# A change to a kernel

A Trainium2 kernel in Tile for eight cores. Each change is traced through the code before it is run; then its result is given, and at the end why.

## The inputs

From the reference program:

~~~python
kernel_name = 'mk_seq_postln_d2_jaxref_r8_f10104'
~~~

The reference program's inputs, by name, type and shape, before any split over the cores:

~~~text
L0_attn_hidden_states: bfloat16 [2, 1024, 256]
L0_attn_Wqkv_w: bfloat16 [4096, 256]
L0_attn_Wqkv_b: bfloat16 [4096]
L0_attn_lambda_q1: bfloat16 [128]
L0_attn_lambda_k1: bfloat16 [128]
L0_attn_lambda_q2: bfloat16 [128]
L0_attn_lambda_k2: bfloat16 [128]
L0_attn_subln_w: bfloat16 [256]
L0_attn_out_w: bfloat16 [256, 2048]
L0_attn_out_b: bfloat16 [256]
L0_ffn_W1: bfloat16 [1024, 256]
L0_ffn_W2: bfloat16 [256, 1024]
L0_ffn_W3: bfloat16 [1024, 256]
L1_attn_Wq: bfloat16 [256, 256]
L1_attn_bq: bfloat16 [256]
L1_attn_Wk: bfloat16 [256, 256]
L1_attn_bk: bfloat16 [256]
L1_attn_Wv: bfloat16 [256, 256]
L1_attn_bv: bfloat16 [256]
L1_attn_Wo: bfloat16 [256, 256]
L1_attn_bo: bfloat16 [256]
L1_ffn_w12: bfloat16 [8, 256, 256]
L1_ffn_w3: bfloat16 [8, 256, 128]
L1_ffn_router_w: bfloat16 [8, 256]
L1_ffn_expert_bias: bfloat16 [8]
L1_ffn_sw1: bfloat16 [1024, 256]
L1_ffn_sw2: bfloat16 [1024, 256]
L1_ffn_sw3: bfloat16 [256, 1024]
~~~

## The kernel

This version passes the check below. Parts that the changes do not touch are left out, as marked.

~~~python
import math
import numpy as np
import concourse.bass as bass
from concourse import mybir
from concourse.libnrt import (
    PhysicalAddress,
    get_dma_mask_from_physical,
    logical_to_physical_core_id,
)
BF = mybir.dt.bfloat16
HF = mybir.dt.float16
F32 = mybir.dt.float32
# ... lines 13 to 15 left out
POOL = mybir.EngineType.Pool
# ... lines 17 to 55 left out
def kernel(tc, ins, outs):
# ... lines 57 to 90 left out
        for ht in range(4):
# ... lines 92 to 106 left out
    with ExitStack() as es:
        wp = es.enter_context(tc.sbuf_pool(name="wp", bufs=1))
        sm = es.enter_context(tc.sbuf_pool(name="sm", bufs=3))
        wk = es.enter_context(tc.sbuf_pool(name="wk", bufs=2))
        l0_stack = ExitStack()
        l0 = l0_stack.enter_context(tc.sbuf_pool(name="l0", bufs=1))
        l0_psum = ExitStack()
        pS = es.enter_context(tc.psum_pool(name="pS", bufs=2))
        pO = l0_psum.enter_context(tc.psum_pool(name="pO", bufs=3))
        pX = l0_psum.enter_context(tc.psum_pool(name="pX", bufs=1))
        def S_tile():
            return pS.tile([128, 2, 512], F32, name="ps_s", tag="s")
        pool = {}
        def O_tile():
            return pool["o"].tile([128, 512], F32, name="ps_o", tag="o")
        pool["o"], pool["x"] = pO, pX
        T = nc.sync.dma_start_transpose
        wq = ins["L0_attn_Wqkv_w"]
        xT = [l0.tile([128, 2, 512], BF, name=f"xT{t}") for t in range(2)]
        wkT = l0.tile([128, 2, 256], BF, name="wkT")
        wqT = l0.tile([128, 2, 512], BF, name="wqT")
        wvT = l0.tile([128, 2, 256], BF, name="wvT")
        outwT = l0.tile([128, 4, 256], BF, name="outwT")
        w1T = wp.tile([128, 2, 1024], BF, name="w1T")
        w3T = wp.tile([128, 2, 1024], BF, name="w3T")
        w2T = l0.tile([128, 8, 256], BF, name="w2T")
        sw1T = wp.tile([128, 2, 1024], BF, name="sw1T")
        sw2T = wp.tile([128, 2, 1024], BF, name="sw2T")
        sw3T = wp.tile([128, 8, 256], BF, name="sw3T")
        w12T = wp.tile([128, 2, 2048], BF, name="w12T")
        we3T = wp.tile([128, 1, 2048], BF, name="we3T")
# ... lines 138 to 161 left out
        ident, m0, hadt = (ct[:, 128 * i : 128 * i + 128] for i in range(3))
# ... lines 163 to 172 left out
        outb = wp.tile([128, 256], BF, name="outb")
        G(out=outb[:], in_=ins["L0_attn_out_b"][:].partition_broadcast(128))
        cl = wp.tile([128, 384 + 1024 + 12], HF, name="cl")
        G(out=cl[:], in_=d_late[:, :])
        cd = wp.tile([128, 1376], HF, name="cd")
        G(cd[:], d_dyn[bass.ds(g_po * 128, 128), :])
        wqr = wp.tile([128, 2, 256], BF, name="wqr")
        wkr = wp.tile([128, 2, 256], BF, name="wkr")
        wvr = wp.tile([128, 2, 256], BF, name="wvr")
        wor = wp.tile([128, 2, 256], BF, name="wor")
        for f, t_, n in ((G, wqr, "Wq"), (G, wkr, "Wk"), (D, wvr, "Wv"), (D, wor, "Wo")):
            f(out=t_[:], in_=ins["L1_attn_" + n][:, :].rearrange("(a p) n -> p a n", p=128))
        bqk = wp.tile([128, 6], BF, name="bqk")
        for i, n in enumerate(("bq", "bk", "bv")):
            D(out=bqk[:, 2 * i : 2 * i + 2], in_=ins["L1_attn_" + n][:].rearrange("(a p) -> p a", p=128))
        bo = wp.tile([128, 256], BF, name="bo")
        D(out=bo[:], in_=ins["L1_attn_bo"][:].partition_broadcast(128))
        rwT = wp.tile([128, 2, 8], BF, name="rwT")
        for a in range(2):
# ... lines 192 to 201 stand in the diff
        nhalf = wp.tile([128, 1], F32, name="nhalf")
        nc.vector.memset(nhalf[:], -0.5)
        epst = wp.tile([128, 1], F32, name="epst")
# ... lines 205 to 207 left out
        def rsqrt_eps(var, eps, mul=1.0):
            v = sm.tile([128, 1], F32, name="rs_v")
            nc.vector.tensor_scalar(out=v[:], in0=var, scalar1=16.0 * mul, scalar2=16.0 * eps, op0=ALU.mult, op1=ALU.add)
            v4 = sm.tile([128, 1], F32, name="rs_v4")
            nc.vector.tensor_scalar(out=v4[:], in0=var, scalar1=4.0 * mul, scalar2=4.0 * eps, op0=ALU.mult, op1=ALU.add)
# ... lines 213 to 216 left out
            nc.vector.tensor_scalar(out=y[:].bitcast(I32), in0=y[:].bitcast(I32), scalar1=0x5F3759E0, scalar2=None, op0=ALU.add)
            for w in (v, v4):
                q = sm.tile([128, 1], F32, name="rs_q")
                nc.vector.scalar_tensor_tensor(out=q[:], in0=y[:], scalar=w[:], in1=y[:], op0=ALU.mult, op1=ALU.mult)
# ... lines 221 to 224 left out
        def layernorm(dst, ps, mul=1.0, on_pool=True):
            st = sm.tile([128, 6], F32, name="ln_st")
            nc.vector.bn_stats(out=st[:], in_=ps)
            mv = sm.tile([128, 2], F32, name="ln_mv")
            nc.vector.bn_aggr(out=mv[:], in_=st[:])
            eps = EPS / mul**2
            if on_pool:
                v = sm.tile([128, 1], F32, name="ln_v")
                nc.vector.tensor_scalar(out=v[:], in0=mv[:, 1:2], scalar1=eps, scalar2=None, op0=ALU.add)
                rs = sm.tile([128, 1], F32, name="ln_rs")
                nc.gpsimd.tensor_tensor(out=rs[:], in0=v[:], in1=nhalf[:], op=ALU.pow)
            else:
                rs = rsqrt_eps(mv[:, 1:2], eps)
            nc.vector.tensor_scalar(out=dst, in0=ps, scalar1=mv[:, 0:1], scalar2=rs[:], op0=ALU.subtract, op1=ALU.mult)
        def transposed(src, dst):
            tp = pool["x"].tile([128, 2, 128], HF, name="tp", tag="x")
# ... lines 241 to 260 stand in the diff
        qkvbf = wp.tile([128, 6], F32, name="qkvbf")
        nc.vector.tensor_copy(qkvbf[:], qkvb[:])
        qT = [l0.tile([128, 4, 512], BF, name=f"qT{t}") for t in range(2)]
        kT = [l0.tile([128, 2, 512], BF, name=f"kT{t}") for t in range(2)]
        va = [l0.tile([128, 4, 258], BF, name=f"va{t}") for t in range(2)]
        for t in range(2):
            nc.vector.memset(va[t][:, :, 256:258], 1.0)
        def evac(dst, src, bcol, on_act):
            if on_act:
                nc.scalar.activation(dst, src, AF.Identity, bias=qkvbf[:, bcol : bcol + 1])
            else:
                nc.vector.tensor_scalar(out=dst, in0=src, scalar1=qkvbf[:, bcol : bcol + 1], scalar2=None, op0=ALU.add)
        def proj_k(qb):
            ps = S_tile()
# ... lines 275 to 280 stand in the diff
            ps = S_tile()
            for m in range(2):
                h = 2 * hp + m
                for a in range(2):
                    nc.tensor.matmul(
                        ps[:, m, :],
                        lhsT=wqT[:, a, 128 * h : 128 * h + 128],
                        rhs=xT[qb][:, a, :].rearrange("p (i j c) -> p i c j", i=4, c=4),
# ... lines 289 to 303 stand in the diff
                    in1=vb[:].unsqueeze(1).broadcast_to([128, 2, 256]),
                    op=ALU.add,
# ... lines 306 to 313 stand in the diff
                ps = S_tile()
                for m in range(2):
                    nc.tensor.matmul(
                        ps[:, m, c0:512],
                        lhsT=kT[kt // 4][:, m, 128 * (kt % 4) : 128 * (kt % 4) + 128],
                        rhs=qT[qb][:, 2 * hp + m, c0:512],
                        start=True,
# ... lines 321 to 326 stand in the diff
                        in0=pt[:, :, c0 : c0 + 128],
                        in1=m0.unsqueeze(1).broadcast_to([128, 2, 128]),
                        op=ALU.mult,
                    )
# ... lines 331 to 338 stand in the diff
                om = O_tile()
                o.append(om)
                for kt in range(i + 1):
                    nc.tensor.matmul(
                        om[:, 0:257],
                        lhsT=pts[qb, hp, kt][:, m, col : col + 128],
                        rhs=va[kt // 4][:, kt % 4, 0:257],
                        start=kt == 0,
                        stop=kt == i,
                    )
                nc.vector.reciprocal(rlall[:, i, hp, m : m + 1], om[:, 256:257])
                if m == 1:
                    t2 = sm.tile([128, 256], F32, name="t2")
# ... lines 352 to 360 stand in the diff
            rr = sm.tile([128, 1], F32, name="rr")
            if i >= 4 and hp:
                rr = rsqrt_eps(ss[:], EPS, 1.0 / 256)
            else:
                lg = sm.tile([128, 1], F32, name="lg")
# ... lines 366 to 386 stand in the diff
        cur = bA
        steps = []
        for st, h in enumerate((1, 2, 4)):
            sv = (w2T, bA, bB)[st][:].rearrange("p (n two h) d -> p n two h d", two=2, h=h)
            dv = (bA, bB, bA)[st][:].rearrange("p (n two h) d -> p n two h d", two=2, h=h)
            for n in range(8 // (2 * h)):
                for j in range(h):
                    for o_, op in ((0, ALU.add), (1, ALU.subtract)):
                        steps.append((dv[:, n, o_, j], sv[:, n, 0, j], sv[:, n, 1, j], op))
        def butterfly(n):
            for o_, a_, b_, op in steps[:n]:
                nc.gpsimd.tensor_tensor(out=o_, in0=a_, in1=b_, op=op)
            del steps[:n]
        def fold_w2(a):
            ps = O_tile()
            nc.tensor.matmul(ps[:], lhsT=hadt, rhs=cur[:, 2 * a : 2 * a + 2, :], start=True, stop=True)
            nc.scalar.activation(w2h[:, 2 * a : 2 * a + 2, :], ps[:].rearrange("p (a b) -> p a b", a=2), AF.Copy, scale=1.0 / 64)
        def enter():
            for n_, t_ in enumerate((xT[0], xT[1], wkT, wqT, wvT, outwT, w1T, w3T, w2T, sw1T, sw2T, sw3T, w12T, we3T)):
                nc.gpsimd.tensor_copy(r1[0][0:1, 0, n_ : n_ + 1], t_[0:1, 0, 0:1])
            return es.enter_context(
                tc.collective(replica_groups=GROUPS, shared_outs=[r1[0][:], r1[1][:], G2[0][:], G2[1][:], ev[0][:], ev[1][:]], sems=6)
            )
        def group_send(make):
            for arm in tc.SwitchCoreId([POOL], n=128):
                me = arm.logical % 8
                b0 = me - me % 4
                tg = _rank_targets(arm, range(b0, b0 + 4), 4)
                for pieces in make(me % 4):
                    cc.remote_dma_fused([_transfer(pa, m, sem.sem, src(r % 4), dst) for r, pa, m in tg for sem, src, dst in [pieces]])
        def send_partial(i):
            def make(me):
                yield (
                    cc.sems[i // 4],
                    lambda r: snd[32 * r : 32 * r + 32, i, :],
                    r1[i // 4][32 * (i % 4) : 32 * (i % 4) + 32, me, :],
                )
            group_send(make)
        qkb = wp.tile([128, 2, 4], F32, name="qkb")
# ... lines 426 to 432 stand in the diff
                nc.vector.tensor_copy(qkb[:, :, par::2], ps[:].rearrange("p (n a) -> p n a", n=2))
                pw = O_tile()
                nc.tensor.matmul(pw[:], lhsT=cl[:, 128 + 128 * par : 256 + 128 * par], rhs=wor[:], start=True, stop=True)
                nc.vector.tensor_copy(wop[:, par::2, :], pw[:].rearrange("p (a n) -> p a n", a=2))
            nc.vector.tensor_scalar(out=qkb[:, 0, :], in0=qkb[:, 0, :], scalar1=0.25, scalar2=None, op0=ALU.mult)
            for ht in range(4):
                nc.gpsimd.tensor_scalar(out=qcb[:, ht, :], in0=cd[:, 256 * ht : 256 * ht + 256], scalar1=qkb[:, 0, ht : ht + 1], scalar2=None, op0=ALU.add)
            bvr = wp.tile([128, 2, 128], BF, name="bvr")
            nc.vector.tensor_copy(bvr[:], bqk[:, 4:6].unsqueeze(2).broadcast_to([128, 2, 128]))
            pb = pool["x"].tile([128, 256], F32, name="ps_bv", tag="x")
            for a in range(2):
                nc.tensor.matmul(pb[:], lhsT=bvr[:, a, :], rhs=wor[:, a, :], start=a == 0, stop=a == 1)
            nc.vector.tensor_tensor(out=bvob[:], in0=pb[:], in1=bo[:], op=ALU.add)
        wqp = wp.tile([128, 2, 16, 32], BF, name="wqp")
        wkp = wp.tile([128, 2, 16, 32], BF, name="wkp")
        xob = wp.tile([128, 2, 256], HF, name="xob")
        lself = wp.tile([128, 128], F32, name="lself")
        hmf = wp.tile([128, 12], F32, name="hmf")
        kc = cl[:, 384:1408]
        P_ = nc.gpsimd
        prep = []
        for t_, s_ in ((wqp, wqr), (wkp, wkr)):
            for a in range(2):
                prep.append((P_.memset, t_[:, a], 0.0))
                prep.append((P_.tensor_copy, t_[:, a, :, 0:16], s_[:, a, :].rearrange("p (h d) -> p h d", d=16)))
        prep.append((P_.tensor_copy, lself[:], cl[:, 0:128]))
# ... lines 459 to 464 stand in the diff
            del prep[:n]
        def lambdas():
            lp = wp.tile([128, 2], F32, name="lp")
            lv = lamt[:].rearrange("p (a b) -> p a b", b=2)
            nc.gpsimd.tensor_tensor(out=lp[:].unsqueeze(2), in0=lv[:, :, 0:1], in1=lv[:, :, 1:2], op=ALU.mult)
# ... lines 470 to 472 left out
            nc.scalar.activation(le[:], lps[:], AF.Exp)
            nc.gpsimd.tensor_scalar(out=nlam[:], in0=le[:, 0:1], scalar1=le[:, 1:2], scalar2=LAMBDA_INIT, op0=ALU.subtract, op1=ALU.add)
            subs = wp.tile([128, 2], F32, name="subs")
            nc.gpsimd.tensor_scalar(out=subs[:], in0=subw[:], scalar1=1.0 - LAMBDA_INIT, scalar2=None, op0=ALU.mult)
            for c in range(4):
                nc.gpsimd.tensor_scalar(out=owT[:, c, :], in0=outwT[:, c, :], scalar1=subs[:, c % 2 : c % 2 + 1], scalar2=None, op0=ALU.mult)
        last = {}
        x2b = [None, None]
        x2T = [None, None]
        def ffn_round(h_out, gw, uw, xin, cw=None):
            ps = S_tile()
            for n, w in ((0, gw), (1, uw)):
                for j in range(4):
                    for a in range(2):
# ... lines 487 to 526 stand in the diff
            def make(me):
# ... lines 528 to 647 stand in the diff
        pool["x"] = es.enter_context(tc.psum_pool(name="pX2", bufs=2, reuse_waits="tile"))
        l1 = es.enter_context(tc.sbuf_pool(name="l1", bufs=1, reuse_waits="tile"))
        q2m = [l1.tile([128, 4, 4, 128], HF, name=f"q2m{t}") for t in range(2)]
        k1 = [l1.tile([128, 4, 512], HF, name=f"k1{t}") for t in range(2)]
        def l1_q(t):
            ps = pool["x"].tile([128, 512], F32, name="ps_q", tag="x")
            for ht in range(4):
                for a in range(2):
# ... lines 656 to 661 stand in the diff
            )
            for hr in range(4):
                nc.vector.tensor_scalar(out=q2m[t][:, hr], in0=q2[:], scalar1=hmf[:, hr : hr + 1], scalar2=None, op0=ALU.mult)
        def l1_kv(t):
            G3 = l1.tile([128, 2, 512], HF, name="G3", bufs=2)
            for a in range(2):
                (nc.vector.tensor_copy if a else nc.gpsimd.tensor_copy)(
# ... lines 669 to 687 stand in the diff
                    nc.scalar.copy(dst, src)
        starts = (0, 128, 224, 288)
        mk1 = cd[:, 1024:1344]
        onT = [[l1.tile([128, 2, 128], HF, name=f"onT{t}{g}") for g in range(2)] for t in range(2)]
        rcall = [l1.tile([128, 4, 128], F32, name=f"rcall{t}") for t in range(2)]
        def masked(dst, n):
            m = mk1 if n == 1 else mk1.unsqueeze(1).broadcast_to([128, n, 320])
            nc.vector.tensor_tensor(out=dst, in0=dst, in1=m, op=ALU.mult)
        def l1_score(ps, t, kh, h, base):
            ht, hr = divmod(h, 4)
            for kk in range(4):
                lo = 32 * kk if kh == t else 0
                c0 = base + (starts[kk] if kh == t else 128 * kk)
                nc.tensor.matmul(
                    ps[:, c0 : c0 + 128 - lo], lhsT=k1[kh][:, ht, 128 * kk : 128 * kk + 128], rhs=q2m[t][:, hr, ht, lo:128], start=True, stop=kh != t or h >= STEEP
                )
                if kh == t and h < STEEP:
                    nc.tensor.matmul(ps[:, c0 : c0 + 32], lhsT=ident, rhs=cd[:, 1344:1376], start=False, stop=True)
        def l1_pv(ot, t, kh, h, pt, base, first, last):
            hr = h % 4
            for kk in range(4):
                lo = 32 * kk if kh == t else 0
                c0 = base + (starts[kk] if kh == t else 128 * kk)
                nc.tensor.matmul(
                    ot[:, lo:128],
                    lhsT=v_of(kh, kk, h),
                    rhs=pt[:, c0 : c0 + 128 - lo],
                    start=False,
                    stop=last and hr == 3 and kk == 3,
                    skip_group_check=True,
                )
# ... lines 719 to 754 stand in the diff
        def l1_out(t):
            ps = pool["x"].tile([128, 256], F32, name="ps_r", tag="x")
# ... lines 757 to 769 stand in the diff
            se = sm.tile([128, 8], F32, name="se")
            nc.vector.tensor_tensor(out=se[:], in0=sc[:], in1=eb[:], op=ALU.add)
# ... lines 772 to 777 left out
            nc.vector.scalar_tensor_tensor(out=k0[:], in0=hmf[:, 4:12], scalar=mf[:, 0:1], in1=sc[:], op0=ALU.is_equal, op1=ALU.mult)
            k1_ = sm.tile([128, 8], F32, name="k1_")
            nc.vector.scalar_tensor_tensor(out=k1_[:], in0=hmf[:, 4:12], scalar=mf[:, 1:2], in1=sc[:], op0=ALU.is_equal, op1=ALU.mult)
            nc.vector.tensor_tensor(out=k0[:], in0=k0[:], in1=k1_[:], op=ALU.add)
            su = sm.tile([128, 1], F32, name="su")
            nc.vector.reduce_sum(su[:], k0[:], axis=AX.X)
# ... lines 784 to 792 stand in the diff
                x3T[t],
# ... lines 794 to 808 stand in the diff
                x3T[t],
                cws[:],
            )
        def ffn1_down(t):
            py = O_tile()
            nc.tensor.matmul(py[:, 0:256], lhsT=ident2[:], rhs=x3[t][:], start=True, stop=False)
            for j in range(16):
# ... lines 816 to 821 stand in the diff
            for b in range(2):
# ... lines 823 to 857 stand in the diff
~~~

## The check

Each version is built for the chip and then run in the instruction-level simulator with its race detector on. The run must end, and the outputs must be finite and agree with the reference within bounds. A version can fail by a data race, a semaphore race, a deadlock, NaN or inf, wrong values, a read of memory that it has not written, or a refusal by the build. The simulator fills memory that was never written with NaN and refuses most reads of bytes that still belong to an earlier tile. Tile gives a tile its slot at its first write; tiles of one tag take their slots in the order in which the code first writes them, while other ready work may be reordered; a deadlock over slots is found when the kernel is built.

## Change 1, to the kernel above

~~~diff
--- before.py
+++ after.py
@@ -192,10 +192,18 @@
             D(out=rwT[:, a, :], in_=ins["L1_ffn_router_w"][:, 128 * a : 128 * a + 128].rearrange("e p -> p e"))
         eb = wp.tile([128, 8], BF, name="eb")
         D(out=eb[:], in_=ins["L1_ffn_expert_bias"][:].partition_broadcast(128))
+        vbase = (0, 672, 768, 128)
+        v1p = [wp.tile([128, 4, 1408], HF, name=f"v1p{t}") for t in range(2)]
+        def v_of(t, kk, h):
+            g, r = divmod(h, 4)
+            w0 = 160 * g + vbase[r] - 32 * r
+            return v1p[t][:, kk, w0 : w0 + 128]
         onesf = wp.tile([128, 128], F32, name="onesf")
         nc.vector.memset(onesf[:], 1.0)
         warm = wp.tile([128, 512], BF, name="warm")
         nc.vector.memset(warm[:], 0.0)
+        for kk in range(4):
+            nc.vector.memset(v1p[0][:, kk], 0.0)
         wps = S_tile()
         for _ in range(9):
             nc.tensor.matmul(wps[:, 0, :], lhsT=warm[:, 0:128], rhs=warm[:], start=True, stop=True)
@@ -241,20 +249,6 @@
             for e in range(2):
                 nc.tensor.transpose(tp[:, e, :], src[:, 128 * e : 128 * e + 128], ident)
             nc.scalar.copy(dst, tp[:])
-        vbase = (0, 672, 768, 128)
-        v1p = [wp.tile([128, 4, 1408], HF, name=f"v1p{t}") for t in range(2)]
-        def v_of(t, kk, h):
-            g, r = divmod(h, 4)
-            w0 = 160 * g + vbase[r] - 32 * r
-            return v1p[t][:, kk, w0 : w0 + 128]
-        for t in range(2):
-            for kk in range(4):
-                (nc.gpsimd if t else nc.vector).memset(v1p[t][:, kk], 0.0)
-            for b0 in vbase:
-                ones = v1p[t][:, :, b0 : b0 + 640].rearrange("p k (g w) -> p k g w", w=160)[:, :, :, 16:17]
-                (nc.gpsimd if t else nc.vector).memset(ones, 1.0)
-        ident2 = wp.tile([128, 128], HF, name="ident2")
-        nc.vector.tensor_scalar(out=ident2[:], in0=ident, scalar1=2.0, scalar2=None, op0=ALU.mult)
         r1 = [wp.tile([128, 4, 256], HF, name=f"r1{t}") for t in range(2)]
         G2 = [wp.tile([128, 4, 2, 128], HF, name=f"G2{t}") for t in range(2)]
         ev = [wp.tile([128, 8, 256], BF, name=f"ev{t}") for t in range(2)]
@@ -275,6 +269,7 @@
             for m in range(2):
                 for a in range(2):
                     nc.tensor.matmul(ps[:, m, :], lhsT=wkT[:, a, 128 * m : 128 * m + 128], rhs=xT[qb][:, a, :], start=a == 0, stop=a == 1)
+            yield
             for m in range(2):
                 evac(kT[qb][:, m, :], ps[:, m, :], 4 + m, False)
         def proj_q(qb, hp):
@@ -289,15 +284,17 @@
                         start=a == 0,
                         stop=a == 1,
                     )
+            yield
             for m in range(2):
                 evac(qT[qb][:, 2 * hp + m, :], ps[:, m, :], 2 * hp + m, m == 0)
-        def proj_v(qb, ihs):
-            for ih in ihs:
+        def proj_v(qb, ih):
+            if True:
                 ps = S_tile()
                 for m in range(2):
                     i = 2 * ih + m
                     for a in range(2):
                         nc.tensor.matmul(ps[:, m, 0:256], lhsT=xT[qb][:, a, 128 * i : 128 * i + 128], rhs=wvT[:, a, :], start=a == 0, stop=a == 1)
+                yield
                 nc.vector.tensor_tensor(
                     out=va[qb][:, 2 * ih : 2 * ih + 2, 0:256],
                     in0=ps[:, :, 0:256],
@@ -306,8 +303,8 @@
                 )
         scale = 128**-0.5
         pts = {}
-        def score(qb, hp, kts):
-            for kt in kts:
+        def score(qb, hp, kt):
+            if True:
                 c0 = max(0, 128 * kt - 512 * qb)
                 pt = l0.tile([128, 2, 512], BF, name="pt", bufs=14)
                 pts[qb, hp, kt] = pt
@@ -321,6 +318,7 @@
                         stop=True,
                     )
                 nc.scalar.activation(pt[:, :, c0:512], ps[:, :, c0:512], AF.Exp, scale=scale)
+                yield
                 if 128 * kt >= 512 * qb:
                     nc.vector.tensor_tensor(
                         out=pt[:, :, c0 : c0 + 128],
@@ -331,8 +329,7 @@
         nlam = wp.tile([128, 1], F32, name="nlam")
         rlall = wp.tile([128, 8, 2, 2], F32, name="rlall")
         oTs = {}
-        ods, obs = {}, {}
-        def pvA(i, hp):
+        def pv(i, hp):
             qb, col = i // 4, 128 * (i % 4)
             o = []
             for m in (1, 0):
@@ -352,9 +349,7 @@
                     nc.vector.tensor_scalar(out=t2[:], in0=om[:, 0:256], scalar1=rlall[:, i, hp, 1:2], scalar2=nlam[:], op0=ALU.mult, op1=ALU.mult)
             od = sm.tile([128, 256], F32, name="od")
             nc.vector.scalar_tensor_tensor(out=od[:], in0=o[1][:, 0:256], scalar=rlall[:, i, hp, 0:1], in1=t2[:], op0=ALU.mult, op1=ALU.subtract)
-            ods[i, hp] = od
-        def pvB(i, hp):
-            od = ods.pop((i, hp))
+            yield
             sq = sm.tile([128, 256], BF, name="sq")
             ss = sm.tile([128, 1], F32, name="ss")
             nc.scalar.activation(sq[:], od[:], AF.Square, accum_out=ss[:])
@@ -366,21 +361,23 @@
                 nc.scalar.activation(lg[:], ss[:], AF.Ln, scale=1.0 / 256, bias=epst[:])
                 nc.scalar.activation(rr[:], lg[:], AF.Exp, scale=-0.5)
             ob = sm.tile([128, 256], HF, name="ob")
+            yield
             nc.vector.tensor_scalar(out=ob[:], in0=od[:], scalar1=rr[:], scalar2=None, op0=ALU.mult)
-            obs[i, hp] = ob
-        def pvC(i, hp):
-            ob = obs.pop((i, hp))
+            yield
             if (i, 0) not in oTs:
                 oTs[i, 0] = l0.tile([128, 4, 128], HF, name="oTs", bufs=5)
             transposed(ob, oTs[i, 0][:, 2 * hp : 2 * hp + 2, :])
+            if hp:
+                yield
+                op = pool["x"].tile([128, 256], F32, name="op", tag="x")
+                for e in range(4):
+                    nc.tensor.matmul(op[:], lhsT=oTs[i, 0][:, e, :], rhs=owT[:, e, :], start=e == 0, stop=e == 3)
+                nc.vector.tensor_copy(snd[:, i, :], op[:])
+                if i >= 4:
+                    send_partial(i)
         snd = l0.tile([128, 8, 256], HF, name="snd")
         owT = l0.tile([128, 4, 256], HF, name="owT")
-        def outproj(i):
-            op = pool["x"].tile([128, 256], F32, name="op", tag="x")
-            for e in range(4):
-                nc.tensor.matmul(op[:], lhsT=oTs[i, 0][:, e, :], rhs=owT[:, e, :], start=e == 0, stop=e == 3)
-            nc.vector.tensor_copy(snd[:, i, :], op[:])
-        es.enter_context(tc.manual_schedule(engines={POOL, mybir.EngineType.PE, mybir.EngineType.Activation}))
+        es.enter_context(tc.manual_schedule(engines={POOL, mybir.EngineType.PE, mybir.EngineType.Activation, mybir.EngineType.DVE}))
         bA = l0.tile([128, 8, 256], HF, name="bA")
         bB = l0.tile([128, 8, 256], HF, name="bB")
         w2h = wp.tile([128, 8, 256], HF, name="w2h")
@@ -426,7 +423,9 @@
         qcb = wp.tile([128, 4, 256], F32, name="qcb")
         wop = wp.tile([128, 4, 256], HF, name="wop")
         bvob = wp.tile([128, 256], F32, name="bvob")
+        ident2 = wp.tile([128, 128], HF, name="ident2")
         def l1_constants():
+            nc.vector.tensor_scalar(out=ident2[:], in0=ident, scalar1=2.0, scalar2=None, op0=ALU.mult)
             for par in range(2):
                 ps = pool["x"].tile([128, 4], F32, name="ps_b", tag="x")
                 nc.tensor.matmul(ps[:], lhsT=cl[:, 128 + 128 * par : 256 + 128 * par], rhs=bqk[:, 0:4], start=True, stop=True)
@@ -459,6 +458,12 @@
         prep.append((P_.tensor_copy, hmf[:], cl[:, 1408:1420]))
         for t in range(2):
             prep.append((lambda o_, a_, b_: P_.tensor_tensor(out=o_, in0=a_, in1=b_, op=ALU.add), xob[:, t, :], xown[:, t, :], outb[:]))
+        for kk in range(4):
+            prep.append((P_.memset, v1p[1][:, kk], 0.0))
+        for t in range(2):
+            for b0 in vbase:
+                ones = v1p[t][:, :, b0 : b0 + 640].rearrange("p k (g w) -> p k g w", w=160)[:, :, :, 16:17]
+                prep.append((P_.memset, ones, 1.0))
         def l1_prep(n):
             for f, *args in prep[:n]:
                 f(*args)
@@ -487,40 +492,56 @@
                         nc.tensor.matmul(ps[:, n, 128 * j : 128 * j + 128], lhsT=w(j, a), rhs=xin[:, a, :], start=a == 0, stop=a == 1)
             th = wk.tile([128, 512], F32, name="th")
             nc.scalar.activation(th[:], ps[:, 0, :], AF.Tanh, scale=0.5)
+            yield
             sg = wk.tile([128, 512], HF, name="sg")
             nc.vector.scalar_tensor_tensor(out=sg[:], in0=th[:], scalar=1.0, in1=ps[:, 0, :], op0=ALU.add, op1=ALU.mult)
             if cw is not None:
                 nc.vector.tensor_tensor(out=sg[:], in0=sg[:], in1=cw, op=ALU.mult)
             nc.vector.tensor_tensor(out=h_out.rearrange("p j t -> p (j t)"), in0=ps[:, 1, :], in1=sg[:], op=ALU.mult)
         x1, x1T, hT, x2 = {}, {}, {}, {}
-        def ffn0_norm(t):
+        def ffn0(t):
             ps = pool["x"].tile([128, 256], F32, name="ps_r", tag="x")
             nc.tensor.matmul(ps[:], lhsT=ident, rhs=xob[:, t, :], start=True, stop=False)
             for s in range(4):
                 nc.tensor.matmul(ps[:], lhsT=ident, rhs=r1[t][:, s, :], start=False, stop=s == 3)
+            yield
             x1[t] = wk.tile([128, 256], HF, name="x1")
-            layernorm(x1[t][:], ps[:], on_pool=t == 1)
-        def ffn0_turn(t):
+            layernorm(x1[t][:], ps[:], on_pool=False)
+            yield
+            yield
             x1T[t] = wk.tile([128, 2, 128], HF, name="x1T")
             transposed(x1[t], x1T[t][:])
             hT[t] = wk.tile([128, 8, 128], HF, name="hT")
-        def ffn0_round(t, k):
-            ffn_round(
-                hT[t][:, 4 * k : 4 * k + 4, :],
-                lambda j, a: w1T[:, a, 512 * k + 128 * j : 512 * k + 128 * j + 128],
-                lambda j, a: w3T[:, a, 512 * k + 128 * j : 512 * k + 128 * j + 128],
-                x1T[t],
-            )
-        def ffn0_down(t):
+            yield
+            rounds = [
+                ffn_round(
+                    hT[t][:, 4 * k : 4 * k + 4, :],
+                    lambda j, a, k=k: w1T[:, a, 512 * k + 128 * j : 512 * k + 128 * j + 128],
+                    lambda j, a, k=k: w3T[:, a, 512 * k + 128 * j : 512 * k + 128 * j + 128],
+                    x1T[t],
+                )
+                for k in range(2)
+            ]
+            next(rounds[0])
+            yield
+            next(rounds[1])
+            next(rounds[0], None)
+            yield
+            next(rounds[1], None)
+            yield
             ps = pool["x"].tile([128, 256], F32, name="ps_r", tag="x")
             nc.tensor.matmul(ps[:], lhsT=ident, rhs=x1[t][:], start=True, stop=False)
             for j in range(8):
                 nc.tensor.matmul(ps[:], lhsT=hT[t][:, j, :], rhs=w2h[:, j, :], start=False, stop=j == 7)
+            yield
             x2[t] = wk.tile([128, 256], HF, name="x2")
-            layernorm(x2[t][:], ps[:], on_pool=t == 1)
-        def ffn0_x2T(t):
+            layernorm(x2[t][:], ps[:], on_pool=False)
+            yield
+            yield
             x2T[t] = wp.tile([128, 2, 128], HF, name=f"x2T{t}")
             transposed(x2[t], x2T[t][:])
+            yield
+            share(t)
         def share(t):
             x2b[t] = wp.tile([128, 256], HF, name=f"x2b{t}")
             nc.gpsimd.tensor_tensor(out=x2b[t][:], in0=x2[t][:], in1=bvob[:], op=ALU.add)
@@ -528,120 +549,70 @@
                 yield (cc.sems[2 + t], lambda r: x2T[t][:], G2[t][:, me, :, :])
             group_send(make)
             cc.wait_inc(cc.sems[2 + t], 16, acquire=[G2[t][:]], expected_ns=3500)
-        proj_k(0)
-        proj_q(0, 0)
-        score(0, 0, [0])
-        proj_q(0, 1)
-        score(0, 0, [1])
-        proj_v(0, [0])
-        score(0, 0, [2])
-        proj_v(0, [1])
-        score(0, 0, [3])
-        score(0, 1, [0])
+        active = []
+        def tick(*new):
+            for g in [*active, *new]:
+                if next(g, g) is g:
+                    if g in active:
+                        active.remove(g)
+                elif g not in active:
+                    active.append(g)
+        def call(f, *args):
+            f(*args)
+            yield
+        def send_first():
+            for i in range(4):
+                send_partial(i)
+            cc.wait_inc(cc.sems[0], 64, acquire=[r1[0][:]])
+            butterfly(24)
+        tick(proj_k(0))
+        tick(proj_q(0, 0))
+        tick()
+        tick(score(0, 0, 0))
+        tick(proj_q(0, 1))
+        tick(score(0, 0, 1))
+        tick(proj_v(0, 0))
+        tick(score(0, 0, 2))
+        tick(proj_v(0, 1))
         lambdas()
-        pvA(0, 0)
-        score(0, 1, [1])
-        pvA(1, 0)
-        score(0, 1, [2])
-        pvB(0, 0)
-        pvA(2, 0)
-        score(0, 1, [3])
-        pvC(0, 0)
-        pvB(1, 0)
-        pvA(3, 0)
-        proj_k(1)
-        pvC(1, 0)
-        pvB(2, 0)
-        pvA(0, 1)
-        proj_q(1, 0)
-        pvC(2, 0)
-        pvB(3, 0)
-        pvA(1, 1)
-        score(1, 0, [0])
-        pvC(3, 0)
-        pvB(0, 1)
-        proj_v(1, [0])
-        pvA(2, 1)
-        score(1, 0, [1])
-        pvC(0, 1)
-        pvB(1, 1)
-        proj_v(1, [1])
-        pvA(3, 1)
-        score(1, 0, [2])
-        outproj(0)
-        pvC(1, 1)
-        pvB(2, 1)
-        score(1, 0, [3])
-        outproj(1)
-        pvC(2, 1)
-        pvB(3, 1)
-        score(1, 0, [4])
-        proj_q(1, 1)
-        outproj(2)
-        pvC(3, 1)
-        pvA(4, 0)
-        score(1, 0, [5])
-        outproj(3)
-        l1_prep(12)
+        l1_prep(99)
+        tick(score(0, 0, 3))
+        tick(score(0, 1, 0), pv(0, 0))
+        tick(score(0, 1, 1), pv(1, 0))
+        tick(score(0, 1, 2), pv(2, 0))
+        tick(score(0, 1, 3), pv(3, 0))
+        tick(proj_k(1), pv(0, 1))
+        tick(proj_q(1, 0), pv(1, 1))
+        tick(score(1, 0, 0), proj_v(1, 0))
+        tick(pv(2, 1), score(1, 0, 1))
+        tick(proj_v(1, 1), pv(3, 1))
+        tick(score(1, 0, 2), proj_q(1, 1))
+        tick(score(1, 0, 3))
+        tick(score(1, 0, 4))
+        tick(pv(4, 0), score(1, 0, 5))
         cc = enter()
-        for i in range(4):
-            send_partial(i)
-        cc.wait_inc(cc.sems[0], 64, acquire=[r1[0][:]])
-        butterfly(24)
-        score(1, 0, [6])
-        pvB(4, 0)
-        pvA(5, 0)
-        score(1, 0, [7])
-        score(1, 1, [0])
-        pvC(4, 0)
-        pvB(5, 0)
-        pvA(6, 0)
-        score(1, 1, [1])
-        score(1, 1, [2])
-        pvC(5, 0)
-        pvB(6, 0)
-        pvA(7, 0)
-        score(1, 1, [3])
-        score(1, 1, [4])
-        pvC(6, 0)
-        pvB(7, 0)
-        pvA(4, 1)
-        score(1, 1, [5])
-        pvC(7, 0)
-        pvA(5, 1)
-        score(1, 1, [6])
-        pvB(4, 1)
-        ffn0_norm(0)
-        score(1, 1, [7])
-        pvC(4, 1)
-        pvB(5, 1)
-        pvA(6, 1)
-        fold_w2(0)
-        fold_w2(1)
-        outproj(4)
-        send_partial(4)
-        pvC(5, 1)
-        pvB(6, 1)
-        ffn0_turn(0)
-        pvA(7, 1)
-        fold_w2(2)
-        fold_w2(3)
-        outproj(5)
-        send_partial(5)
-        pvC(6, 1)
-        pvB(7, 1)
-        ffn0_round(0, 0)
-        outproj(6)
-        send_partial(6)
-        pvC(7, 1)
-        ffn0_round(0, 1)
-        outproj(7)
-        send_partial(7)
+        send_first()
+        tick(pv(5, 0), score(1, 0, 6))
+        tick(score(1, 0, 7))
+        tick(pv(6, 0), score(1, 1, 0))
+        tick(score(1, 1, 1))
+        tick(pv(7, 0), score(1, 1, 2))
+        tick(score(1, 1, 3))
+        tick(score(1, 1, 4))
+        tick(pv(4, 1), score(1, 1, 5))
+        tick(score(1, 1, 6))
+        tick(pv(5, 1), score(1, 1, 7))
+        tick(ffn0(0))
+        tick(call(fold_w2, 0), call(fold_w2, 1))
+        tick(pv(6, 1))
+        tick(call(fold_w2, 2), call(fold_w2, 3))
+        tick(pv(7, 1))
+        tick(call(l1_constants))
+        for _ in range(4):
+            tick()
         cc.wait_inc(cc.sems[1], 64, acquire=[r1[1][:]])
-        ffn0_down(0)
-        l1_constants()
-        ffn0_x2T(0)
-        share(0)
+        while active:
+            tick()
         l0_psum.close()
         l0_stack.close()
         pool["o"] = es.enter_context(tc.psum_pool(name="pO2", bufs=2, reuse_waits="tile"))
@@ -656,6 +627,7 @@
                     nc.tensor.matmul(
                         ps[:, 128 * ht : 128 * ht + 128], lhsT=wqp[:, a, 4 * ht : 4 * ht + 4, :], rhs=x2T[t][:, a, :], start=a == 0, stop=a == 1
                     )
+            yield
             q2 = l1.tile([128, 4, 128], HF, name="q2", bufs=2)
             nc.vector.scalar_tensor_tensor(
                 out=q2[:], in0=ps[:].rearrange("p (h j) -> p h j", h=4), scalar=0.25, in1=qcb[:, :, 128 * t : 128 * t + 128], op0=ALU.mult, op1=ALU.add
@@ -669,19 +641,26 @@
                     G3[:, a, :].rearrange("p (k r j) -> p r k j", r=4, j=32),
                     G2[t][:, :, a, :].rearrange("p r (k j) -> p r k j", j=32),
                 )
-            for ht in range(4):
-                ps = S_tile()[:, 0, :]
-                for a in range(2):
-                    nc.tensor.matmul(ps[:, :], lhsT=wkp[:, a, 4 * ht : 4 * ht + 4, :], rhs=G3[:, a, :], start=a == 0, stop=a == 1)
-                nc.vector.scalar_tensor_tensor(
-                    out=k1[t][:, ht, :], in0=ps[:, :], scalar=qkb[:, 1, ht : ht + 1], in1=kc[:, 512 * t : 512 * t + 512], op0=ALU.add, op1=ALU.add
-                )
+            yield
+            for hh in range(2):
+                ps = S_tile()
+                for n in range(2):
+                    ht = 2 * hh + n
+                    for a in range(2):
+                        nc.tensor.matmul(ps[:, n, :], lhsT=wkp[:, a, 4 * ht : 4 * ht + 4, :], rhs=G3[:, a, :], start=a == 0, stop=a == 1)
+                yield
+                for n in range(2):
+                    ht = 2 * hh + n
+                    nc.vector.scalar_tensor_tensor(
+                        out=k1[t][:, ht, :], in0=ps[:, n, :], scalar=qkb[:, 1, ht : ht + 1], in1=kc[:, 512 * t : 512 * t + 512], op0=ALU.add, op1=ALU.add
+                    )
             for kp in range(2):
                 ps = S_tile()
                 for j in range(2):
                     kt = 2 * kp + j
                     for a in range(2):
                         nc.tensor.matmul(ps[:, j, 0:256], lhsT=G3[:, a, 128 * kt : 128 * kt + 128], rhs=wvr[:, a, :], start=a == 0, stop=a == 1)
+                yield
                 for r in range(4):
                     src = ps[:, :, 0:256].rearrange("p j (g r d) -> p j g r d", r=4, d=16)[:, :, :, r, :]
                     dst = v1p[t][:, 2 * kp : 2 * kp + 2, vbase[r] : vbase[r] + 640].rearrange("p j (g w) -> p j g w", w=160)[:, :, :, 0:16]
@@ -719,36 +698,32 @@
         def l1_norm(ot, t, g):
             osb = l1.tile([128, 256], F32, name="osb", bufs=2)
             nc.scalar.copy(osb[:], ot[:, 0:256])
+            yield
             pl = pool["x"].tile([128, 256], F32, name="ps_l", tag="x")
             nc.tensor.matmul(pl[:], lhsT=lself[:], rhs=osb[:], start=True, stop=True)
+            yield
             rc = rcall[t][:, 2 * g : 2 * g + 2, :].rearrange("p h j -> p (h j)")
             nc.vector.reciprocal(rc, pl[:])
             nc.vector.tensor_tensor(out=onT[t][g][:].rearrange("p h j -> p (h j)"), in0=osb[:], in1=rc, op=ALU.mult)
-        def attend(t, kh, ots, first, last, pairs=range(8)):
+        def attend(t, kh, ots, first, last, hh):
             w = 320 if kh == t else 512
-            def weigh(hh, pt):
-                g, ht = hh // 4, hh // 2
-                for n in range(2):
-                    l1_pv(ots[g][:, 128 * (ht % 2) : 128 * (ht % 2) + 128], t, kh, 2 * hh + n, pt[:, n, :], 0, first, last)
-                if last and hh % 4 == 3:
-                    l1_norm(ots[g], t, g)
-            prev = None
-            for hh in pairs:
-                g, ht = hh // 4, hh // 2
-                if first and hh % 4 == 0:
-                    ots.append(O_tile())
-                    nc.tensor.matmul(ots[g][:, 0:256], lhsT=warm[:, 0:128], rhs=warm[:, 0:256], start=True, stop=False, skip_group_check=True)
-                ps = S_tile()
-                for n in range(2):
-                    l1_score(ps[:, n, :], t, kh, 2 * hh + n, 0)
-                pt = l1.tile([128, 2, 512], BF, name="p1", bufs=4)
-                nc.scalar.activation(pt[:, :, 0:w], ps[:, :, 0:w], AF.Exp)
-                if kh == t:
-                    masked(pt[:, :, 0:320], 2)
-                if prev:
-                    weigh(*prev)
-                prev = (hh, pt)
-            weigh(*prev)
+            g, ht = hh // 4, hh // 2
+            if first and hh % 4 == 0:
+                ots.append(O_tile())
+                nc.tensor.matmul(ots[g][:, 0:256], lhsT=warm[:, 0:128], rhs=warm[:, 0:256], start=True, stop=False, skip_group_check=True)
+            ps = S_tile()
+            for n in range(2):
+                l1_score(ps[:, n, :], t, kh, 2 * hh + n, 0)
+            pt = l1.tile([128, 2, 512], BF, name="p1", bufs=4)
+            nc.scalar.activation(pt[:, :, 0:w], ps[:, :, 0:w], AF.Exp)
+            yield
+            if kh == t:
+                masked(pt[:, :, 0:320], 2)
+            yield
+            for n in range(2):
+                l1_pv(ots[g][:, 128 * (ht % 2) : 128 * (ht % 2) + 128], t, kh, 2 * hh + n, pt[:, n, :], 0, first, last)
+            if last and hh % 4 == 3:
+                yield from l1_norm(ots[g], t, g)
         x3 = [l1.tile([128, 256], HF, name=f"x3{t}") for t in range(2)]
         x3T = [l1.tile([128, 2, 128], HF, name=f"x3T{t}") for t in range(2)]
         cb = [l1.tile([128, 8], HF, name=f"cb{t}") for t in range(2)]
@@ -757,13 +732,16 @@
             nc.tensor.matmul(ps[:], lhsT=ident, rhs=x2b[t][:], start=True, stop=False)
             for ht in range(4):
                 nc.tensor.matmul(ps[:], lhsT=onT[t][ht // 2][:, ht % 2, :], rhs=wop[:, ht, :], start=False, stop=ht == 3)
+            yield
             layernorm(x3[t][:], ps[:])
-        def l1_turn(t):
+            yield
+            yield
             transposed(x3[t], x3T[t][:])
-        def router(t):
+            yield
             pl = pool["x"].tile([128, 8], F32, name="ps_rt", tag="x")
             for a in range(2):
                 nc.tensor.matmul(pl[:], lhsT=x3T[t][:, a, :], rhs=rwT[:, a, :], start=a == 0, stop=a == 1)
+            yield
             sc = sm.tile([128, 8], F32, name="sc")
             nc.scalar.activation(sc[:], pl[:], AF.Tanh, scale=0.5)
             nc.vector.tensor_scalar(out=sc[:], in0=sc[:], scalar1=0.5, scalar2=0.5, op0=ALU.mult, op1=ALU.add)
@@ -784,9 +762,11 @@
             nc.vector.tensor_scalar(out=su[:], in0=su[:], scalar1=1e-9, scalar2=None, op0=ALU.add)
             nc.vector.reciprocal(su[:], su[:])
             nc.vector.tensor_scalar(out=cb[t][:], in0=k0[:], scalar1=su[:], scalar2=None, op0=ALU.mult)
+            cbb[t] = l1.tile([128, 8, 128], HF, name="cbb", bufs=2)
+            nc.gpsimd.tensor_copy(cbb[t][:], cb[t][:].unsqueeze(2).broadcast_to([128, 8, 128]))
         h1 = [l1.tile([128, 16, 128], HF, name=f"h1{t}") for t in range(2)]
         def ffn1_shared(t, k):
-            ffn_round(
+            yield from ffn_round(
                 h1[t][:, 4 * k : 4 * k + 4, :],
                 lambda j, a: sw1T[:, a, 512 * k + 128 * j : 512 * k + 128 * j + 128],
                 lambda j, a: sw2T[:, a, 512 * k + 128 * j : 512 * k + 128 * j + 128],
@@ -794,15 +774,12 @@
             )
         cbb = {}
         def ffn1_routed(t, k):
-            if k == 0:
-                cbb[t] = l1.tile([128, 8, 128], HF, name="cbb", bufs=2)
-                nc.gpsimd.tensor_copy(cbb[t][:], cb[t][:].unsqueeze(2).broadcast_to([128, 8, 128]))
             cps = O_tile()
             for j in range(4):
                 nc.tensor.matmul(cps[:, 128 * j : 128 * j + 128], lhsT=cbb[t][:, 4 * k + j, :], rhs=ident, start=True, stop=True)
             cws = l1.tile([128, 512], HF, name="cws", bufs=2)
             nc.scalar.copy(cws[:], cps[:])
-            ffn_round(
+            yield from ffn_round(
                 h1[t][:, 8 + 4 * k : 12 + 4 * k, :],
                 lambda j, a: w12T[:, a, 1024 * k + 256 * j : 1024 * k + 256 * j + 128],
                 lambda j, a: w12T[:, a, 1024 * k + 256 * j + 128 : 1024 * k + 256 * j + 256],
@@ -816,6 +793,7 @@
                 rhs = sw3T[:, j, :] if j < 8 else we3T[:, 0, 256 * (j - 8) : 256 * (j - 8) + 256]
                 nc.tensor.matmul(py[:, 0:256], lhsT=h1[t][:, j, :], rhs=rhs, start=False, stop=j == 15)
             fin = wp.tile([128, 256], BF, name=f"fin{t}")
+            yield
             layernorm(fin[:], py[:, 0:256], mul=0.5)
             inc = cc.remote_dma_broadcast_einops(ev[t][:], fin[:], remote_sem=cc.sems[4 + t], repeat="R p d -> S p R d")
             cc.wait_inc(cc.sems[4 + t], inc, acquire=[ev[t][:]])
@@ -823,35 +801,43 @@
                 ovw = out[b, 512 * t : 512 * t + 512, :].rearrange("(j c) d -> j (c d)", c=4)
                 nc.sync.dma_start(out=ovw, in_=ev[t][:, 4 * b : 4 * b + 4, :].rearrange("j c d -> j (c d)"))
         ot0, ot1 = [], []
-        ffn0_norm(1)
-        l1_q(0)
-        ffn0_turn(1)
-        l1_kv(0)
-        ffn0_round(1, 0)
-        ffn0_round(1, 1)
-        attend(0, 0, ot0, True, True, range(0, 4))
-        ffn0_down(1)
-        attend(0, 0, ot0, True, True, range(4, 8))
-        ffn0_x2T(1)
-        share(1)
-        l1_q(1)
-        attend(1, 0, ot1, True, False, range(0, 4))
-        l1_out(0)
-        attend(1, 0, ot1, True, False, range(4, 8))
-        l1_turn(0)
-        l1_kv(1)
-        router(0)
-        attend(1, 1, ot1, False, True)
-        ffn1_shared(0, 0)
-        l1_out(1)
-        ffn1_shared(0, 1)
-        ffn1_routed(0, 0)
-        l1_turn(1)
-        router(1)
-        ffn1_routed(0, 1)
-        ffn1_shared(1, 0)
-        ffn1_down(0)
-        ffn1_shared(1, 1)
-        ffn1_routed(1, 0)
-        ffn1_routed(1, 1)
-        ffn1_down(1)
+        tick(l1_q(0))
+        tick(l1_kv(0))
+        for _ in range(4):
+            tick()
+        tick(ffn0(1))
+        for hh in range(8):
+            tick(attend(0, 0, ot0, True, True, hh))
+        while active:
+            tick()
+        tick(l1_q(1), l1_out(0))
+        tick()
+        for hh in range(8):
+            tick(attend(1, 0, ot1, True, False, hh))
+        tick(l1_kv(1))
+        while active:
+            tick()
+        for hh in range(8):
+            tick(attend(1, 1, ot1, False, True, hh))
+        tick(ffn1_shared(0, 0))
+        tick()
+        tick(ffn1_shared(0, 1))
+        tick()
+        tick(l1_out(1))
+        tick(ffn1_routed(0, 0))
+        tick()
+        tick(ffn1_routed(0, 1))
+        tick()
+        tick()
+        tick(ffn1_down(0))
+        tick(ffn1_shared(1, 0))
+        tick(ffn1_shared(1, 1))
+        while active:
+            tick()
+        tick(ffn1_routed(1, 0))
+        tick(ffn1_routed(1, 1))
+        while active:
+            tick()
+        tick(ffn1_down(1))
+        while active:
+            tick()
~~~

### Trace

**1. Hunks in order.**
- `v1p`, `vbase`, `v_of` move up. `v1p[0]` is zeroed on DVE; the old memsets and `ident2` leave.
- `proj_k`, `proj_q`, `proj_v`, `score` become generators. PSUM tag "s" (pool pS, bufs=2) may stay held across a `yield`.
- `pvA/B/C` and `outproj` merge into generator `pv`: tags od, ob (bufs=3), oTs (5), "o" in pO (3), "x" in pX (bufs=1).
- `manual_schedule` gains DVE.
- `ident2` is written in `l1_constants`. `prep` gains `v1p[1]` zeros and the ones columns on Pool.
- `ffn_round` yields after Tanh. `ffn0` merges norm, turn, rounds, down and share, using tag "x", x1, x1T, hT, x2.
- The layer-0 call list becomes `tick(...)`.
- `l1_q`, `l1_kv`, `l1_norm`, `attend`, `l1_out` with the router, and the `ffn1_*` functions become generators. `cbb` moves into `l1_out`. The tail list becomes ticks.

**2. v1p writers.** Does every byte get written before `v_of` reads it? `memset(v1p[0][:, kk], 0.0)` for four kk on DVE, `P_.memset, v1p[1][:, kk]` on Pool, then the ones at column 16 of each 160-wide group. The last window is 768+640=1408, exactly the width. `l1_prep(99)` runs all of the Pool memsets before layer 1. The ones on `v1p[0]` cross engines, but the zeros are traced first, so the dependency points the right way.

**3. How tick orders work.** `for g in [*active, *new]` advances old generators first, in start order, then the new ones. PE, ACT, DVE and Pool are all kept in written order from here on. Over a slot, an instruction here can therefore only be stuck if a tile's first write needs a slot whose last reader is written later. That is the test for each tag.

**4. First ticks, tag "s".** T1 `proj_k(0)` matmuls. T2 its evac, then `proj_q(0,0)` matmuls. T3 evac. T4 `score(0,0,0)`, whose Exp reads its S tile before the yield. At most one S tile is held at a time across ticks, and it is evacuated by an active generator before the new ones write. With two slots nothing sticks. T17 starts `score(1,0,0)` and `proj_v(1,0)`; `proj_q(1,0)` was evacuated earlier in that tick. Fine.

**5. Masks before reads.** Does `pv(4,0)` read an unmasked diagonal? `score(1,0,4)` runs at T22; its mask is the active step of T23, traced before the new `pv(4,0)` of T23. `pv(4,1)` at T31 has the same relation to `score(1,1,4)` at T30. Values are right there.

**6. pt, bufs=14.** The 15th tile is (1,0,6) at T24. All eight qb=0 tiles had their last reader by `pv(3,1)` stage 0 at T19. The 23rd is (1,1,6) at T32, with (1,0,0) last read by `pv(7,0)` at T28. No shortage.

**7. snd before send_first.** pv's stages are: 0 od, 1 ss/rr, 2 ob, 3 transpose, 4 (hp=1 only) the `op` product. `pv(0,1)` starts at T15 and reaches stage 4 at T19; `pv(1,1)` T20; `pv(2,1)` starts T18, stage 4 at T22; `pv(3,1)` starts T19, stage 4 at T23. `send_first` follows T23, so all four `snd` slices exist. oTs 0 to 3 are also done before oTs 4 is written at T26.

**8. Tag "x" with pX bufs=1, while only pv uses it.** Stage 3: transposes into tp, then `nc.scalar.copy(dst, tp[:])` in the same stage. Stage 4: matmuls into `op`, then `nc.vector.tensor_copy(snd[:, i, :], op[:])` in the same stage. Each is drained before the next "x" tile is written. One slot suffices up to T33.

**9. Does ffn0 hold the single "x" slot across a yield?** It does: `ps = pool["x"].tile([128, 256], F32, name="ps_r", tag="x")`, five matmuls, then `yield`, and only the next stage runs `layernorm(x1[t][:], ps[:], on_pool=False)`. What is active then?
- T31: `tick(pv(4, 1), score(1, 1, 5))`, pv(4,1) stage 0.
- T32: stage 1, rsqrt.
- T33: stage 2, ob; new pv(5,1) stage 0.
- T34: stage 3, transpose into tp, copied out; pv(5,1) stage 1; then new `ffn0(0)` writes ps_r into the one slot and yields.
- T35: the active list is pv(4,1), pv(5,1), the last score if it has a step left, ffn0(0). First comes pv(4,1) stage 4: `op = pool["x"].tile(...)` and its matmuls. Only later in T35 does ffn0(0) reach layernorm.

So the first `op` matmul needs the slot of ps_r. The last readers of ps_r are `bn_stats` and the final `tensor_scalar` of layernorm on DVE.

**10. Could DVE run layernorm earlier?** In written order `nc.vector.tensor_copy(snd[:, i, :], op[:])` for i=4 precedes layernorm, and DVE is now in `engines={POOL, ... Activation, mybir.EngineType.DVE}`. That copy waits for the `op` matmuls on PE, which wait for the release of ps_r, which waits for layernorm behind that copy on DVE. The circle closes. No other slot exists: pX is `bufs=1`, and its replacement pX2 is opened only after `l0_psum.close()`. The Trainium skill gives PSUM eight banks, taken by pS 2×2, pO 3 and pX 1, so no spare bank lies behind it. In the old version norm and evacuation stood together within `ffn0_norm`.

**11. Other holds, briefly.** `ffn0(0)`'s later `ps_r` for the down product is again held across a yield; `call(l1_constants)` and the late pv stages use the same tag, so further collisions are possible. In layer 1 pX2 has two slots; `l1_q(1)` and `l1_out(0)` both hold "x" at once, and both are first in line to drain in the following tick. These come after the first failure.

**12. Weighing.** No race or unwritten read was found before T35. The cycle at T35 is fixed by written order on PE and DVE, so it does not depend on timing. The forecast is a deadlock over the pX slot, found when the kernel is built.

Verdict before the run: it deadlocks (chance of passing: 4 in 100).

### Result

The version deadlocked.

~~~text
concourse.bass_interp.DeadlockException: Deadlock detected!
Tile op_1510 (needed by I-1511, InstMatmult from kernel.py::374) is waiting for a slot of tag 'x' of pool 'pX' (bufs=1); all of that tag's slots are held by ps_r_1504.
If the tiles on a line above must be live at the same time, raise bufs= for their tag or give some of them another tag.
Core 0, ins I-1512, InstMatmult from kernel.py::374 deadlocked waiting for instruction I-1511, InstMatmult from kernel.py::374 to start in instruction I-1512
Core 0, ins I-1513, InstMatmult from kernel.py::374 deadlocked waiting for instruction I-1512, InstMatmult from kernel.py::374 to start in instruction I-1513
Core 0, ins I-1515, InstTensorCopy from kernel.py::375 deadlocked waiting for instruction I-1514, InstMatmult from kernel.py::374 to complete in instruction I-1515
Core 0, ins I-1516, BassTileSwitchBlock from kernel.py::408 deadlocked waiting for instruction I-1515, InstTensorCopy from kernel.py::375 to complete in instruction I-1516
Core 0, ins I-1645, InstTensorScalarPtr from kernel.py::365 deadlocked waiting for instruction I-1515, InstTensorCopy from kernel.py::375 to start in instruction I-1645
Core 0, ins I-1648, InstBNStats from kernel.py::235 deadlocked waiting for instruction I-1645, InstTensorScalarPtr from kernel.py::365 to start in instruction I-1648
Core 0, ins I-1650, InstBNStatsAggregate from kernel.py::237 deadlocked waiting for instruction I-1648, InstBNStats from kernel.py::235 to complete in instruction I-1650
Core 0, ins I-1652, InstTensorScalarPtr from kernel.py::218 deadlocked waiting for instruction I-1650, InstBNStatsAggregate from kernel.py::237 to complete in instruction I-1652
Core 0, ins I-1654, InstTensorScalarPtr from kernel.py::2
~~~

## Trying a fix

Steps 9 and 10 found this fault: ps_r_1504 is the tile of ffn0(0), op_1510 that of pv(4, 1), I-1511 its first matmul, and I-1515 the copy ahead of I-1648. A second "x" bank lets the yield stay; pO can give one, since it holds nothing across ticks.

~~~diff
--- before.py
+++ after.py
@@ -113,6 +113,6 @@
         l0_psum = ExitStack()
         pS = es.enter_context(tc.psum_pool(name="pS", bufs=2))
-        pO = l0_psum.enter_context(tc.psum_pool(name="pO", bufs=3))
-        pX = l0_psum.enter_context(tc.psum_pool(name="pX", bufs=1))
+        pO = l0_psum.enter_context(tc.psum_pool(name="pO", bufs=2))
+        pX = l0_psum.enter_context(tc.psum_pool(name="pX", bufs=2))
         def S_tile():
             return pS.tile([128, 2, 512], F32, name="ps_s", tag="s")
~~~

Only ffn0(0) holds "x" across ticks in layer 0, so one slot stays free, also at T41, where the down product is held while pv(7, 1) transposes. Banks stay 4 + 2 + 2 = 8. pv needs two "o" tiles, both read in its stage 0. In layer 1 at most two "x", two "o" and two "s" tiles are held by count. The remaining risk is a hidden fault in left-out lines or in the remote exchange. Chance of passing: 86 in 100.

The patched version passed the check.

The build no longer stops and the whole check passes, so the circle over "x" is gone in the simulator; the patched version was not run on a chip. This cures the fault. DVE stays in `manual_schedule` and the yields stay. It gives up pO's third bank, and with it one "o" tile of overlap. With one "x" slot, moving the layernorm of `x1` ahead of the first `yield` of `ffn0` is by the code another place to mend, not run here. Dropping that `yield` is not enough: `ffn0(0)` would then fill its second `ps_r` in tick 40 and drain it in tick 41, and in tick 40 `pv(6, 1)` writes `op` and copies it on DVE, which by the code closes the same circle again.

## Why change 1 failed

A tile's first write waits for a slot, and engines in the manual schedule keep written order. A one-slot tag therefore deadlocks when a held tile's last reader stands, on its own engine, behind an instruction that waits for the next tile of that tag to be written. Both halves come from the code and the message. Before the change `ffn0_norm` wrote and normalised `ps_r` in one call, and DVE was not in the manual schedule.

On a chip. The build stops while the instructions are being ordered, so no program exists and nothing reaches a chip.

The trace in hindsight. Steps 9 and 10 decided it, and their tick count holds. Step 9's hedge about a last score closes: `score(1, 1, 7)` ended in tick 34. Step 10 leaves out the `ob` scaling of `pv(5, 1)` (likely I-1645), which by the code stands between the copy and BNStats.

Step 11's "further collisions are possible" is not settled by the runs, since the patched version has two "x" slots. By the code the second `ps_r` is held from tick 41 to 42. The transposes of `pv(7, 1)` would wait for it in tick 41 with one slot, but their evacuation is on ACT, and in tick 42 the norm comes on DVE ahead of the `snd` copy. So no second circle shows there.

To carry over. When calls become generators that yield between filling a PSUM tile and draining it, and the draining engine is put in written order, list for every tag which generator resumes first and takes that tag's next slot. With one slot, a tile held over a yield deadlocks if, before its holder drains it, another generator writes the tag's next tile and evacuates that on the same engine.
